# A change to a kernel

A Trainium2 kernel in Tile. Each change is traced through the code before it is run; then its result is given, and at the end why.

## The inputs

From the reference program:

~~~python
kernel_name = 'mk_decoder_postln_d4_seqx_r8_1b4884'
~~~

The reference program's inputs, by name, type and shape:

~~~text
x: float32 [128, 64, 128]
ctx_1024: float32 [128, 64, 128]
mask_BxS2_ik0: int32 [128, 64]
mask_Bx1xSxS2_bk0: bool [128, 1, 64, 64]
L0_attn_gate_w: float32 [128, 8]
L0_attn_gate_b: float32 [8]
L0_attn_w1: float32 [8, 128, 512]
L0_attn_b1: float32 [8, 512]
L0_attn_w2: float32 [8, 512, 128]
L0_attn_b2: float32 [8, 128]
L0_xattn_Wq: float32 [128, 128]
L0_xattn_bq: float32 [128]
L0_xattn_Wk: float32 [128, 128]
L0_xattn_bk: float32 [128]
L0_xattn_Wv: float32 [128, 128]
L0_xattn_bv: float32 [128]
L0_ffn_W1: float32 [512, 128]
L0_ffn_b1: float32 [512]
L0_ffn_W2: float32 [128, 512]
L0_ffn_b2: float32 [128]
L1_attn_Wq: float32 [128, 128]
L1_attn_Wk: float32 [128, 128]
L1_attn_Wv: float32 [128, 128]
L1_attn_Wo: float32 [128, 128]
L1_attn_lambda_q1: float32 [8]
L1_attn_lambda_k1: float32 [8]
L1_attn_lambda_q2: float32 [8]
L1_attn_lambda_k2: float32 [8]
L1_xattn_W_q: float32 [128, 128]
L1_xattn_W_k: float32 [128, 128]
L1_xattn_W_v: float32 [128, 128]
L1_xattn_b_v: float32 [128]
L1_xattn_W_o: float32 [128, 128]
L1_xattn_b_o: float32 [128]
L1_ffn_router_w: float32 [32, 128]
L1_ffn_router_b: float32 [32]
L1_ffn_weights1: float32 [32, 128, 32]
L1_ffn_bias1: float32 [32, 32]
L1_ffn_weights2: float32 [32, 32, 128]
L1_ffn_bias2: float32 [32, 128]
L2_attn_Wq: float32 [128, 128]
L2_attn_Wk: float32 [64, 128]
L2_attn_Wv: float32 [64, 128]
L2_attn_Wo: float32 [128, 128]
L2_attn_bo: float32 [128]
L2_xattn_q_w: float32 [128, 128]
L2_xattn_q_b: float32 [128]
L2_xattn_k_w: float32 [128, 128]
L2_xattn_k_b: float32 [128]
L2_xattn_v_w: float32 [128, 128]
L2_xattn_v_b: float32 [128]
L2_ffn_dw_kernel: float32 [128, 1, 3]
L2_ffn_dw_bias: float32 [128]
L2_ffn_pw_w: float32 [128, 128]
L2_ffn_pw_b: float32 [128]
L2_ffn_router_w: float32 [8, 128]
L2_ffn_router_b: float32 [8]
L2_ffn_expert_w: float32 [8, 128, 128]
L2_ffn_expert_b: float32 [8, 128]
L2_ffn_out_w: float32 [128, 128]
L2_ffn_out_b: float32 [128]
L2_ffn_norm_w: float32 [128]
L2_ffn_ff_down_w: float32 [32, 128]
L2_ffn_ff_down_b: float32 [32]
L2_ffn_ff_up_w: float32 [128, 32]
L2_ffn_ff_up_b: float32 [128]
L3_attn_W_qkva: float32 [384, 128]
L3_attn_gamma: float32 [128]
L3_xattn_Wq: float32 [128, 128]
L3_xattn_bq: float32 [128]
L3_xattn_Wk: float32 [128, 128]
L3_xattn_bk: float32 [128]
L3_xattn_Wv: float32 [128, 128]
L3_xattn_bv: float32 [128]
L3_xattn_Wo: float32 [128, 128]
L3_xattn_bo: float32 [128]
L3_ffn_wg: float32 [128, 8]
L3_ffn_W1: float32 [8, 128, 512]
L3_ffn_b1: float32 [8, 512]
L3_ffn_W2: float32 [8, 512, 128]
L3_ffn_b2: float32 [8, 128]
~~~

## The kernel

This version passes the check below. Parts that the changes do not touch are left out, as marked.

~~~python
import math
from contextlib import ExitStack
import numpy as np
import concourse.bass as bass
import concourse.tile as tile
from concourse import mybir
from concourse.masks import make_identity
from concourse._compat import with_exitstack
F32 = mybir.dt.float32
BF16 = mybir.dt.bfloat16
I32 = mybir.dt.int32
U8 = mybir.dt.uint8
AF = mybir.ActivationFunctionType
ALU = mybir.AluOpType
AX = mybir.AxisListType
PSUM = bass.MemoryType.PSUM
DRAM = bass.MemoryType.DRAM
P = 128
B, S, D = 128, 64, 128
NTOK = B * S
TPC = 4
CT = TPC * P
BPC = CT // S
NC = NTOK // CT
H, HD = 16, 8
FF, FK = 512, 4
E8, E32 = 8, 32
CAP = int(NTOK / E8 * 1.25) + 1
GR = 256
MOE_BATCHES = [range(0, 3), range(3, 8), range(8, 16)]
SWITCH_BATCHES = [range(0, 8), range(8, 16)]
LAMBDA_INIT = 0.8 - 0.6 * math.exp(-0.3 * 1)
LN_EPS = 1e-5
NEG = -1e30
SELBIG = float(2.0**100)
RSQRT_SEED = 1597463007.0
SPACES = {
    "wts": (8 * P, 3), "tab": (1024, 2), "h": (8 * 512, 2), "e": (2048, 2),
    "xT": (512, 2), "r": (512, 3), "qT": (512, 2), "kT": (BPC * (S + 2), 2), "o": (512, 2), "oT": (512, 2),
    "tmp": (512, 2), "t1": (320, 2), "ye": (512, 2),
}
LAYER_WEIGHTS = ["l0x", "l0f", "l1a", "l1x", "l1f", "l2a", "l2x", "l2f", "l3a", "l3x"]
def _rope_tables():
    f32 = np.float32
    inv = (1.0 / 10000.0 ** (np.arange(0, HD, 2, dtype=f32) / f32(HD))).astype(f32)
    pos = np.arange(S, dtype=f32)
    freqs = np.repeat(pos[:, None] * inv[None, :], 2, axis=-1)
    sv = ((np.arange(0, HD, 2, dtype=f32) + f32(0.4 * HD)) / f32(1.4 * HD)).astype(f32)
    power = (pos - S // 2) / f32(512.0)
    sc = (sv[None, :] ** power[:, None]).astype(f32)
    sc = np.concatenate([sc, sc], axis=-1)
    c, s = np.cos(freqs), np.sin(freqs)
    rows = [np.tile(t.T, (H, 1)) for t in (c * sc, s * sc, c * (1.0 / sc), s * (1.0 / sc))]
    return np.stack(rows, 1).astype(f32)
def _constants():
    f32 = np.float32
    p = np.arange(P)
    q, par = p % S, p // S
    k = np.arange(S)
    out = {}
    hmask = (p[:, None] // HD % 4 == np.arange(4)[None]).astype(f32)
    vm2 = (par[:, None] == np.arange(2)[None]).astype(f32)
    rev8 = np.broadcast_to(E8 - np.arange(E8), (P, E8)).astype(f32)
    rev32 = np.broadcast_to(E32 - np.arange(E32), (P, E32)).astype(f32)
    iota = np.broadcast_to(np.arange(P), (P, P)).astype(f32)
    token = (P * np.arange(NTOK // P)[None] + p[:, None]).astype(f32)
    out["small"] = np.concatenate([hmask, vm2, rev8, rev32, iota, token], 1)
    g, r = p // 32, p % 32
    at = r[:, None] + 32 * np.arange(2)[None]
    idh = (at[:, :, None] == k).astype(f32)
    keep = (k < at[:, :, None]) | ((at[:, :, None] == 0) & (k == 0))
    causal = np.where(keep, 0.0, NEG).astype(f32)
    slopes = 2.0 ** -(4 * g[:, None] + np.arange(4)[None] + 1.0)
    dist = np.abs(at[:, :, None] - k)
    alibi = -dist[:, :, None, :] * slopes[:, None, :, None]
    neg = -(r[:, None] % 16 == np.arange(16)[None]).astype(f32)
    one = (r[:, None] == np.arange(32)[None]).astype(f32)
# ... lines 78 to 91 left out
_SMALL = {}
# ... lines 93 to 96 left out
def _square(w):
    return w.reshape(P, -1, P)
def _tall(w):
    return w.reshape(-1, P, P).transpose(1, 0, 2)
_WEIGHTS = {
# ... lines 102 to 122 left out
_NBLOCKS = {"l0x": 3, "l0f": 8, "l1a": 6, "l1x": 4, "l1f": 16, "l2a": 4, "l2x": 3, "l2f": 11, "l3a": 3, "l3x": 4}
_COLS = [
# ... lines 125 to 146 left out
_ROWS = [
# ... lines 148 to 161 left out
_ROW_WIDTH = {"gateb": 8, "l1frb": 32, "l2frb": 8, "lam": 32}
def _spans(names_widths):
    at, o = {}, 0
    for n, w in names_widths:
        at[n] = (o, o + w)
        o += w
    return at, o
_COL_AT, _NCOL = _spans([(n, w) for n, w, _ in _COLS])
_ROW_AT, _NROW = _spans([(n, _ROW_WIDTH.get(n, P)) for n, _ in _ROWS])
# ... lines 171 to 188 left out
def tile_decoder(ctx: ExitStack, tc: tile.TileContext, a, out):
    nc = tc.nc
    const = ctx.enter_context(tc.tile_pool(name="const", bufs=1))
    slots = ctx.enter_context(tc.tile_pool(name="slots", bufs=1))
    space = ctx.enter_context(tc.tile_pool(name="space", bufs=2))
    sm = ctx.enter_context(tc.tile_pool(name="sm", bufs=2))
    psA = ctx.enter_context(tc.tile_pool(name="psA", bufs=5, space=PSUM))
    psB = ctx.enter_context(tc.tile_pool(name="psB", bufs=3, space=PSUM))
    dram = ctx.enter_context(tc.tile_pool(name="dram", bufs=1, space=DRAM))
    mm = nc.tensor.matmul
    V, A, G = nc.vector, nc.scalar, nc.gpsimd
# ... lines 200 to 202 left out
    def resident(name, shape, src, eng=None):
        t = const.tile(shape, F32, tag=name, name=name)
        (eng or nc.sync).dma_start(out=t, in_=src)
        return t
    def work(tag, shape=(P, 512), name=None, dt=F32):
        width, bufs = SPACES[tag]
        t = space.tile([P, width], F32, tag=tag, name=name or tag, bufs=bufs)
        n = math.prod(shape[1:])
        t = t if dt == F32 else t.bitcast(dt)
        t = t[: shape[0], :n]
        if len(shape) > 2:
            ax = "abcd"[: len(shape) - 1]
            t = t.rearrange(f"p ({' '.join(ax)}) -> p {' '.join(ax)}", **dict(zip(ax[1:], shape[2:])))
        return t
    X = [const.tile([P, TPC, D], F32, tag=f"x{c}", name=f"x{c}") for c in range(NC)]
# ... lines 218 to 221 left out
    def slot(n, shape, name):
        return slots.tile(list(shape), F32, tag=f"slot{n}", name=name)
# ... lines 224 to 227 left out
    W = {}
    def load_weights(n):
        if 0 < n < 11:
            name = LAYER_WEIGHTS[n - 1]
            parts = []
            for o in range(0, _NBLOCKS[name], 8):
                k = min(8, _NBLOCKS[name] - o)
                parts.append(work("wts", (P, k, P), f"w_{name}{o}"))
                nc.sync.dma_start(out=parts[-1], in_=a["w_" + name][:, o : o + k, :])
            W[n] = parts[0] if len(parts) == 1 else parts
    def table(name, shape, src):
        t = work("tab", shape, name)
        nc.sync.dma_start(out=t, in_=src)
        return t
    def col(n):
        return cols[:, _COL_AT[n][0] : _COL_AT[n][1]]
    def row(n):
        return rows[:, _ROW_AT[n][0] : _ROW_AT[n][1]]
    def sc(n):
        return small[:, _SMALL[n][0] : _SMALL[n][1]]
    ident = const.tile([P, P], F32, tag="ident", name="ident")
    make_identity(nc, ident)
    def bank(name):
        return psB.tile([P, 512], F32, tag="m", name=name)
    def wide(name):
        return psA.tile([P, 512], F32, tag="s", name=name)
    def transposed(src, name, bias=None, scale=None, pad=False):
        ps = bank(f"{name}_ps")
        for t in range(TPC):
            nc.tensor.transpose(ps[:, t * P : (t + 1) * P], src[:, t, :], ident)
        dst = work(name)
        if bias is not None:
            A.activation(dst, ps, AF.Identity, bias=bias)
        elif scale is not None:
            A.activation(dst, ps, AF.Identity, scale=scale)
        else:
            A.copy(dst, ps)
        return dst
    def rsqrt(v, n, name):
        y = sm.tile([P, n], F32, tag=f"rsy{n}", name=f"{name}_y")
        u = sm.tile([P, n], F32, tag=f"rsu{n}", name=f"{name}_u")
        b = sm.tile([P, n], I32, tag=f"rsb{n}", name=f"{name}_b")
        V.tensor_single_scalar(b, v.bitcast(I32), 1, ALU.logical_shift_right)
        V.tensor_scalar(y.bitcast(I32), b, -1.0, RSQRT_SEED, ALU.mult, ALU.add)
        for _ in range(3):
            V.tensor_tensor(u, y, y, ALU.mult)
            V.scalar_tensor_tensor(u, u, -0.5, v, ALU.mult, ALU.mult)
            V.scalar_tensor_tensor(y, u, 1.5, y, ALU.add, ALU.mult)
        return y
    def ln_stats(r, v):
        st = sm.tile([P, TPC, 6], F32, tag="lnst", name="lnst")
        mv = sm.tile([P, TPC, 2], F32, tag="lnmv", name="lnmv")
        for t in range(TPC):
            V.bn_stats(st[:, t, :], r[:, t, :])
        for t in range(TPC):
            V.bn_aggr(mv[:, t, :], st[:, t, :])
        V.tensor_scalar(v, mv[:, :, 1], LN_EPS, None, ALU.add)
        return mv
    def ln_apply(c, r, mv, y, store=False, on_act=False):
        if on_act:
            s = sm.tile([P, TPC], F32, tag="lns", name="lns")
            V.scalar_tensor_tensor(s, mv[:, :, 0], -1.0, y, ALU.mult, ALU.mult)
        for t in range(TPC):
            if on_act:
                A.activation(X[c][:, t, :], r[:, t, :], AF.Identity, bias=s[:, t : t + 1], scale=y[:, t : t + 1])
            else:
                G.tensor_scalar(X[c][:, t, :], r[:, t, :], mv[:, t, 0:1], y[:, t : t + 1], ALU.subtract, ALU.mult)
        if store:
            nc.sync.dma_start(out=out_v[c], in_=X[c])
    def layernorm(c, r, store=False, on_act=False):
        v = sm.tile([P, TPC], F32, tag="lnv", name="lnv")
        mv = ln_stats(r, v)
        ln_apply(c, r, mv, rsqrt(v, TPC, "ln"), store, on_act)
    def with_bias(c, name):
        xb = work("r", (P, TPC, D), "xb")
        G.tensor_tensor(xb, X[c], row(name)[:, None, :].to_broadcast([P, TPC, D]), ALU.add)
        return xb
    def add_norm(c, y, base=None):
        r = work("r", (P, TPC, D)) if base is None else base
        V.tensor_tensor(r, y.rearrange("p (t d) -> p t d", t=TPC), X[c] if base is None else base, ALU.add)
        layernorm(c, r)
    def pipelined(items, first, second):
        state = None
        for i in items:
            new = first(i)
            if state is not None:
                second(*state)
            state = (i, new)
        second(*state)
    def first_of(l, n, revn, shape, name, s=None, oh=None):
        m = sm.tile([P, 32, 1], F32, tag="fo_m", name=f"{name}_m")[:, : shape[1]]
        full = [*shape, n]
        V.tensor_reduce(m[:, :, 0], l, AX.X, ALU.max)
        if s is None:
            s = sm.tile(full, F32, tag=f"fo_s{shape[1]}_{n}", name=f"{name}_s")
            oh = sm.tile(full, F32, tag=f"fo_o{shape[1]}_{n}", name=f"{name}_o", bufs=4)
        V.tensor_tensor(s, l, m.to_broadcast(full), ALU.is_equal)
        V.tensor_tensor(s, s, sc(revn)[:, None, :].to_broadcast(full), ALU.mult)
        k = sm.tile([P, 32, 1], F32, tag="fo_k", name=f"{name}_k")[:, : shape[1]]
        V.tensor_reduce(k[:, :, 0], s, AX.X, ALU.max)
        V.tensor_tensor(oh, s, k.to_broadcast(full), ALU.is_equal)
        return oh, m
    def logits(srcT, w, n, bias, name, l=None):
        ps = bank(f"{name}_ps")
        for t in range(TPC):
            mm(ps[:, t * n : (t + 1) * n], srcT[:, t * P : (t + 1) * P], w, start=True, stop=True)
        if l is None:
            l = sm.tile([P, TPC, n], F32, tag=f"lg{n}", name=name)
        v = ps[:, : TPC * n].rearrange("p (t e) -> p t e", t=TPC)
        V.tensor_tensor(l, v, bias[:, None, :].to_broadcast([P, TPC, n]), ALU.add)
        return l
    def top2(l, name):
        full = [P, TPC, E8]
        o1, m1 = first_of(l, E8, "rev8", [P, TPC], f"{name}1")
        V.scalar_tensor_tensor(l, o1, NEG, l, ALU.mult, ALU.add)
        o2, m2 = first_of(l, E8, "rev8", [P, TPC], f"{name}2")
        d = sm.tile([P, TPC, 1], F32, tag="t2d", name=f"{name}_d")
        V.tensor_tensor(d, m1, m2, ALU.subtract)
        p = sm.tile([P, 2, TPC, 1], F32, tag="t2p", name=f"{name}_p")
        A.activation(p[:, 0], d, AF.Sigmoid)
        A.activation(p[:, 1], d, AF.Sigmoid, scale=-1.0)
        w = sm.tile(full, F32, tag="t2w", name=f"{name}_w")
        V.tensor_tensor(w, o1, p[:, 0].to_broadcast(full), ALU.mult)
        V.tensor_tensor(o2, o2, p[:, 1].to_broadcast(full), ALU.mult)
        V.tensor_tensor(w, w, o2, ALU.add)
        return w
    class Sorted:
        def __init__(s, which, top, batches, src, wg, bias, act, cap=None, store=False):
            s.which, s.top, s.batches, s.src, s.wg, s.bias, s.act, s.cap, s.store = which, top, batches, src, wg, bias, act, cap, store
            s.at, s.loaded, s.done, s.carry = {}, {}, set(), None
            s.rout = [dram.tile([s.count(b) * GR, D], F32, tag=f"{which}_rout{b}", name=f"{which}_rout{b}") for b in range(len(batches))]
            s.items = [(b, g) for b in range(len(batches)) for g in range(s.count(b))]
            s.n, s.last = 0, None
        def count(s, b):
            return (s.top * len(s.batches[b]) * CT + E8 * (GR - 1)) // GR
        def plan_steps(s, b):
            return 2 + len(s.batches[b]) * (1 + s.top)
        def plan(s, b):
            cs, K = s.batches[b], s.top
            T, G_ = len(cs) * TPC, s.count(b)
            full = [P, T, E8]
            R = [work("tab", (P, 4, T * E8), f"plan{n}") for n in range(2)]
            LG, sc_, o1, o2, ahead, ts, x, oh = (R[k // 4][:, k % 4].rearrange("p (t e) -> p t e", t=T) for k in range(8))
            for i, c in enumerate(cs):
                xT = transposed(X[c], "xT")
                ps = bank("lg_ps")
                for t in range(TPC):
                    mm(ps[:, t * E8 : (t + 1) * E8], xT[:, t * P : (t + 1) * P], col(s.wg), start=True, stop=True)
                to, l = LG[:, i * TPC : (i + 1) * TPC], ps[:, : TPC * E8].rearrange("p (t e) -> p t e", t=TPC)
                if s.bias:
                    V.tensor_tensor(to, l, row(s.bias)[:, None, :].to_broadcast([P, TPC, E8]), ALU.add)
                else:
                    V.tensor_copy(to, l)
                yield
            share = sm.tile([P, 2, 32], F32, tag=f"plw{b}", name="plw", bufs=1)[:, :K, :T]
            _, m1 = first_of(LG, E8, "rev8", [P, T], "p1", sc_, o1)
            if K == 2:
                V.scalar_tensor_tensor(LG, o1, NEG, LG, ALU.mult, ALU.add)
                _, m2 = first_of(LG, E8, "rev8", [P, T], "p2", sc_, o2)
                d = sm.tile([P, 32], F32, tag="pld", name="pld", bufs=1)[:, :T]
                V.tensor_tensor(d, m1[:, :, 0], m2[:, :, 0], ALU.subtract)
                A.activation(share[:, 0], d, AF.Sigmoid)
                A.activation(share[:, 1], d, AF.Sigmoid, scale=-1.0)
                V.tensor_tensor(oh, o1, o2, ALU.add)
            else:
                V.tensor_tensor(x, LG, m1.to_broadcast(full), ALU.subtract)
                A.activation(x, x, AF.Exp)
                V.tensor_reduce(share[:, 0], x, AX.X, ALU.add)
                V.reciprocal(share[:, 0], share[:, 0])
                oh = o1
            inn, tot = bank("in_ps"), bank("tot_ps")
            ohf = oh.rearrange("p t e -> p (t e)")
            mm(inn[:, : T * E8], sq[:, 1, :], ohf, start=True, stop=True)
            mm(tot[:, : T * E8], sq[:, 2, :], ohf, start=True, stop=True)
            yield
            V.tensor_copy(ts, tot[:, : T * E8].rearrange("p (t e) -> p t e", t=T))
            ones = x.rearrange("p t e -> p (t e)")
            V.memset(ones, 1.0)
            for e in range(E8):
                V.tensor_tensor_scan(ahead[:, :, e], ones[:, :T], ts[:, :, e], 0.0, ALU.mult, ALU.add)
            n = sm.tile([P, 3, E8], F32, tag="pln", name="pln")
            ni = sm.tile([P, E8], I32, tag="plni", name="plni")
            V.tensor_scalar(n[:, 0], ahead[:, T - 1, :], float(GR - 1), None, ALU.add)
            V.tensor_copy(ni, n[:, 0])
            V.tensor_single_scalar(ni, ni, GR.bit_length() - 1, ALU.logical_shift_right)
            V.tensor_copy(n[:, 0], ni)
            V.tensor_tensor_scan(n[:, 1], ones[:, :E8], n[:, 0], 0.0, ALU.mult, ALU.add)
            V.tensor_tensor(n[:, 2], n[:, 1], n[:, 0], ALU.subtract)
            V.tensor_scalar(n[:, 2], n[:, 2], float(GR), None, ALU.mult)
            if s.cap:
                carry = sm.tile([P, E8], F32, tag="plr", name="plr")
                if s.carry is None:
                    V.tensor_copy(carry, ahead[:, T - 1, :])
                else:
                    V.tensor_tensor(carry, ahead[:, T - 1, :], s.carry, ALU.add)
            V.tensor_tensor(ahead, ahead, ts, ALU.subtract)
            V.tensor_tensor(ahead, ahead, inn[:, : T * E8].rearrange("p (t e) -> p t e", t=T), ALU.add)
            pos = sm.tile([P, 2, 32], F32, tag="plp", name="plp", bufs=1)[:, :K, :T]
            if s.cap:
                V.tensor_tensor(sc_, o1, ahead, ALU.mult) if s.carry is None else (
                    V.tensor_tensor(sc_, ahead, s.carry[:, None, :].to_broadcast(full), ALU.add),
                    V.tensor_tensor(sc_, o1, sc_, ALU.mult),
                )
                s.carry = carry
                V.tensor_reduce(pos[:, 0], sc_, AX.X, ALU.add)
                V.tensor_scalar(pos[:, 0], pos[:, 0], float(s.cap), None, ALU.is_lt)
                V.tensor_tensor(share[:, 0], share[:, 0], pos[:, 0], ALU.mult)
            V.tensor_tensor(ahead, ahead, n[:, 2][:, None, :].to_broadcast(full), ALU.add)
            where = sm.tile([P, 2, 32], I32, tag=f"pli{b}", name="pli", bufs=1)[:, :K, :T]
            for k, o in enumerate((o1, o2)[:K]):
                V.tensor_tensor(sc_, o, ahead, ALU.mult)
                V.tensor_reduce(pos[:, k], sc_, AX.X, ALU.add)
            V.tensor_copy(where, pos)
            hl = sm.tile([P, 2, 2, 32], I32, tag="plhi", name="plhi", bufs=1)[:, :, :K, :T]
            hf = sm.tile([P, 2, 2, 32], F32, tag="plhf", name="plhf", bufs=1)[:, :, :K, :T]
            V.tensor_single_scalar(hl[:, 0], where, 7, ALU.logical_shift_right)
            V.tensor_single_scalar(hl[:, 1], where, P - 1, ALU.bitwise_and)
            V.tensor_copy(hf, hl)
            cmp = work("t1", (P, 40, E8), "plc")[:, :G_]
            V.tensor_tensor(
                cmp, n[:, 1][:, None, :].to_broadcast([P, G_, E8]), sc("iota")[:, :G_, None].to_broadcast([P, G_, E8]), ALU.is_le
            )
            gf = sm.tile([P, 40], F32, tag="plg", name="plg", bufs=1)[:, :G_]
            whose = sm.tile([P, 40], I32, tag=f"plh{b}", name="plh", bufs=1)[:, :G_]
            V.tensor_reduce(gf, cmp, AX.X, ALU.add)
            V.tensor_scalar(gf, gf, float(E8 - 1), None, ALU.min)
            V.tensor_copy(whose, gf)
            yield
            nb = 2 * G_
            tf = sm.tile([P, 80], F32, tag="pltf", name="pltf", bufs=1)[:, :nb]
            first = True
            for i in range(len(cs)):
                for k in range(K):
                    one = work("wts", (P, TPC, 2, P), "one")
                    for t in range(TPC):
                        n_ = i * TPC + t
                        V.tensor_scalar(one[:, t, 0, :], sc("iota"), hf[:, 1, k, n_ : n_ + 1], None, ALU.is_equal)
                        tok = sc("token")[:, s.first(b) + n_ : s.first(b) + n_ + 1]
                        V.tensor_scalar(one[:, t, 1, :nb], sc("iota")[:, :nb], hf[:, 0, k, n_ : n_ + 1], tok, ALU.is_equal, ALU.mult)
                    ps = bank("tok_ps")[:, :nb]
                    for t in range(TPC):
                        mm(ps, one[:, t, 0, :], one[:, t, 1, :nb], start=(t == 0), stop=(t == TPC - 1))
                    if first:
                        V.tensor_copy(tf, ps)
                    else:
                        V.tensor_tensor(tf, tf, ps, ALU.add)
                    first = False
                    if (i, k) == (len(cs) - 1, K - 1):
                        tokens = sm.tile([P, 80], I32, tag=f"plt{b}", name="plt", bufs=1)[:, :nb]
                        V.tensor_copy(tokens, tf)
                        s.at[b] = where, share, whose, tokens
                    yield
        def first(s, b):
            return s.batches[b][0] * TPC if s.src is not None and len(s.src) == 1 else 0
# ... lines 482 to 517 left out
        def output(s, n, hT):
            b, g = s.items[n]
            _, w2, v, _ = s.loaded.pop(n)
            y = bank("y")
            for i in range(2):
                for k in range(FK):
                    mm(y[:, i * P : (i + 1) * P], hT[:, k, i * P : (i + 1) * P], w2[:, k, :], start=(k == 0), stop=(k == FK - 1))
            yo = work("o", (P, 2, D), "yo")
            V.tensor_tensor(yo, y[:, :GR].rearrange("p (i d) -> p i d", i=2), v[:, FK:][:, None, :].to_broadcast([P, 2, D]), ALU.add)
            nc.sync.dma_start(out=s.rout[b][g * GR : (g + 1) * GR, :].rearrange("(i p) d -> p i d", p=P), in_=yo)
        def finish(s, b):
            where, share, _, _ = s.at[b]
            K, rows_ = s.top, s.count(b) * GR
            for i, c in enumerate(s.batches[b]):
                got = [work(tag, (P, TPC, D), "got") for tag in ("oT", "ye")[:K]]
                for t in range(TPC):
                    n = i * TPC + t
                    for k in range(K):
                        G.indirect_dma_start(
                            out=got[k][:, t, :], out_offset=None, in_=s.rout[b][:, :],
                            in_offset=bass.IndirectOffsetOnAxis(ap=where[:, k, n : n + 1], axis=0), bounds_check=rows_ - 1, oob_is_err=False,
                        )
                yield
                r = work("r", (P, TPC, D))
                for t in range(TPC):
                    n = i * TPC + t
                    V.scalar_tensor_tensor(r[:, t, :], got[0][:, t, :], share[:, 0, n : n + 1], X[c][:, t, :], ALU.mult, ALU.add)
                    if K == 2:
                        V.scalar_tensor_tensor(r[:, t, :], got[1][:, t, :], share[:, 1, n : n + 1], r[:, t, :], ALU.mult, ALU.add)
                layernorm(c, r, store=s.store, on_act=True)
                s.done.add(c)
                yield
        def all_groups(s):
            nb = len(s.batches)
            for n in range(2):
                s.fetch(n)
            for b in range(nb):
# ... lines 555 to 563 left out
                for g in range(total):
                    if s.n + 2 < len(s.items):
                        s.fetch(s.n + 2)
                    hT = s.hidden(s.n)
                    if s.last:
                        s.output(*s.last)
                    s.last = (s.n, hT)
                    s.n += 1
                    while done < -(-todo * (g + 1) * 6 // (total * 5)):
                        next(aside, None)
                        done += 1
                for _ in aside:
                    pass
            s.output(*s.last)
    moe = Sorted("l0", 2, MOE_BATCHES, [a["x"]], "gatew", "gateb", AF.Gelu_apprx_tanh)
    moe_end = moe.finish(len(MOE_BATCHES) - 1)
    def moe_top2():
        for _ in moe.plan(0):
            pass
        moe.all_groups()
    def moe_done(c):
        next(moe_end, None)
        next(moe_end, None)
        while c not in moe.done:
            next(moe_end)
    CTX = [None] * NC
    def load_context():
        for g in range(0, NC, 8):
            t = work("h", (P, 8 * TPC, D), "cin")
            for c in range(8):
                nc.sync.dma_start(out=t[:, c * TPC : (c + 1) * TPC, :], in_=c_in[g + c])
            for c in range(8):
                ps = bank("ctx_ps")
                for k in range(TPC):
                    nc.tensor.transpose(ps[:, k * P : (k + 1) * P], t[:, c * TPC + k, :], ident)
                CTX[g + c] = slot(g + c, (P, 512), f"ctx{g + c}")
                (A.copy if c % 2 else V.tensor_copy)(CTX[g + c], ps)
    def projected(w, srcT, name, bias=None):
        ps = bank(f"{name}_ps")
        mm(ps, w, srcT, start=True, stop=True)
        t = work(name)
        if bias is None:
            A.copy(t, ps)
        else:
            A.activation(t, ps, AF.Identity, bias=bias)
        return t
    def xattn_single():
        w = W[1]
        scale = 1.0 / math.sqrt(D)
        def scores(c):
# ... lines 614 to 618 left out
            s = psA.tile([P, TPC, S], F32, tag="s", name="s1_ps")
# ... lines 620 to 632 left out
            m = sm.tile([P, TPC, 1], F32, tag="m1", name="m1")
# ... lines 634 to 637 left out
            den = sm.tile([P, TPC], F32, tag="den1", name="den1")
# ... lines 639 to 661 left out
    def ffn_ternary():
        w = W[2]
        wt = work("tab", (P, 2, FK, P), "tern")
        for n in range(2):
            src = w[:, 4 * n : 4 * n + 4, :].rearrange("p k m -> p (k m)")
            t = work("tmp", (P, 512), "absw")
            s = sm.tile([P, 1], F32, tag="terns", name="terns")
# ... lines 669 to 681 left out
        def hidden(c):
            xT = transposed(X[c], "xT")
            xb = with_bias(c, "l0fb2")
            hT = work("h", (P, FK, 512), "hT")
            for k in range(0, FK, 2):
                ps = [wide("h_ps") for _ in range(2)]
                for j in range(2):
                    mm(ps[j], wt[:, 0, k + j, :], xT, start=True, stop=True)
                for j in range(2):
                    A.activation(hT[:, k + j, :], ps[j], AF.Gelu, bias=col("l0fb1")[:, k + j : k + j + 1])
            return hT, xb
        def output(c, state):
            hT, xb = state
            y = bank("y")
            for t in range(TPC):
                for k in range(FK):
                    mm(y[:, t * P : (t + 1) * P], hT[:, k, t * P : (t + 1) * P], wt[:, 1, k, :], start=(k == 0), stop=(k == FK - 1))
            add_norm(c, y, xb)
        pipelined(range(NC), hidden, output)
    half = const.tile([P, 816], BF16, tag="half", name="half")
# ... lines 702 to 705 left out
    identh = const.tile([P, P], BF16, tag="identh", name="identh")
    V.tensor_copy(identh, ident)
    VX = [const.tile([P, BPC * 8 * 34], F32, tag=f"vx{n}", name=f"vx{n}") for n in range(2)]
    def rows32(t, g):
        return t[32 * g : 32 * g + 32]
    def mha(prepare, wv, finish, mask=None, diff=False):
# ... lines 712 to 715 left out
        vxs = [v[:, : BPC * 8 * wide_v].rearrange("p (b n w) -> p b n w", b=BPC, n=8) for v in VX]
        for v in vxs:
            G.memset(v, 0.0)
            for i in range(2):
                G.tensor_copy(v[:, :, :, 2 * dh + i], sc("vm2")[:, i : i + 1, None].to_broadcast([P, BPC, 8]))
        def expanded(x, n, eb):
            for h in range(4):
                mine = sc("hmask")[:, h : h + 1]
                dst = eb[:, n, h, :]
                if h < 2:
                    A.activation(dst, x, AF.Identity, scale=mine)
                else:
                    (G if h == 2 else V).tensor_scalar(dst, x, mine, None, ALU.mult)
        def load(c):
            st[c] = {}
            st[c]["steps"] = prepare(c, st[c])
        def project(c):
            s = st[c]
            s["eb"] = work("h", (P, 2, 4, 512), "eb")
            for n in range(2):
                x = s["steps"](n)
                s["qk"[n]] = x
                expanded(x, n, s["eb"])
        def project_v(c):
            src, vx = st[c]["src"], vxs[c % 2]
            per = dh * 8
            ps = [bank("v_ps") for _ in range(BPC * per // 512)]
            nb = 512 // per
            for b in range(BPC):
                for i in range(2):
                    w = wv if diff else wv.rearrange("p (n i d) -> p i n d", n=8, i=2)[:, i]
                    mm(
                        ps[b // nb][i * S : (i + 1) * S, b % nb * per : (b % nb + 1) * per],
                        src[:, b * S : (b + 1) * S], w, start=True, stop=True,
                    )
            for n, v in enumerate(ps):
                for i in range(2):
                    q = slice(i * S, (i + 1) * S)
                    A.copy(
                        vx[q, n * nb : (n + 1) * nb, :, i * dh : (i + 1) * dh],
                        v[q].rearrange("p (b n d) -> p b n d", b=nb, n=8),
                    )
        def scores(c, hf):
            s = st[c]
            if hf == 0:
                s["m"] = sm.tile([P, 4, TPC, 4], F32, tag="m64", name="m64")
            ps = [wide(f"s{g}_ps") for g in range(4)]
            more = mask is not None
            for u in range(2):
                for j in range(2):
                    b = slice((4 * hf + 2 * u + j) * S, (4 * hf + 2 * u + j + 1) * S)
                    for g in range(4):
                        mm(
                            ps[g][j * S : (j + 1) * S, u * 256 : (u + 1) * 256].rearrange("p (h k) -> p h k", h=4),
                            rows32(s["q"], g)[:, b], rows32(s["eb"], g)[:, 1, :, b],
                            start=(u == 0), stop=(u == 1 and not more), skip_group_check=True,
                        )
            if more:
                mask(c, hf, ps, None)
            for g in range(4):
                V.tensor_reduce(
                    s["m"][:, g, 2 * hf : 2 * hf + 2, :].rearrange("p t h -> p (t h)"),
                    ps[g].rearrange("p (n k) -> p n k", k=S), AX.X, ALU.max,
                )
        def split_maxima(c):
            s = st[c]
            m = s["m"].rearrange("p g t h -> p g (t h)")
            hl = s["hl"] = sm.tile([P, 4, 2, 16], BF16, tag="hl", name="hl")
            V.tensor_copy(hl[:, :, 0, :], m)
            V.tensor_tensor(hl[:, :, 1, :], m, hl[:, :, 0, :], ALU.subtract)
        def maxima(c):
            s = st[c]
            ps = bank("mT_ps").bitcast(BF16)[:, :P]
            nc.tensor.transpose(ps, s["hl"].rearrange("p g n t -> p (g n t)"), identh)
            s["mT"] = sm.tile([P, P], BF16, tag="mT", name="mT")
            V.tensor_copy(s["mT"], ps)
        def weights(c, hf):
            s = st[c]
            ps = [wide(f"t{g}_ps") for g in range(4)]
            for u in range(2):
                for j in range(2):
                    b = slice((4 * hf + 2 * u + j) * S, (4 * hf + 2 * u + j + 1) * S)
                    for i in range(2):
                        for g in range(4):
                            mm(
                                ps[g][i * S : (i + 1) * S].rearrange("p (u a j q) -> p u a j q", u=2, a=2, j=2)[:, u, :, j, :],
                                rows32(s["k"], g)[:, b], rows32(s["eb"], g)[:, 0, i::2, b],
                                start=(u == 0 and j == 0), stop=False, skip_group_check=True,
                            )
            if mask is not None:
                mask(c, hf, None, ps)
            for u in range(2):
                for a_ in range(2):
                    for i in range(2):
                        n = 4 * (2 * hf + u) + 2 * a_ + i
                        for g in range(4):
                            mm(
                                ps[g][i * S : (i + 1) * S, (2 * u + a_) * P : (2 * u + a_ + 1) * P],
                                rows32(half, g)[:, 768 + n : 769 + n].to_broadcast([32, S]), rows32(s["mT"], g),
                                start=False, stop=(u == 1 and a_ == 1), skip_group_check=True,
                            )
            e = work("e", (P, 4, 512))
            for g in range(4):
                A.activation(e[:, g, :], ps[g], AF.Exp, scale=scale)
            s["e"] = s.get("e", []) + [e]
        def values(c, hf):
            s = st[c]
            if hf == 0:
                s["o"] = work("o", (P, TPC, D))
                s["tmp"] = work("ye", (P, 2, 8, 2, 16), "dtmp") if diff else None
            e, o, vx = s["e"][hf], s["o"], vxs[c % 2]
            ev = e.rearrange("p g (u a j q) -> p g u a j q", u=2, a=2, j=2)
            n_t = 1 if diff else 2
            for u0 in range(0, 2, n_t):
                ps = bank("av_ps")
                av = ps[:, : n_t * 8 * wide_v].rearrange("p (n w) -> p n w", w=wide_v)
                for u in range(u0, u0 + n_t):
                    for n in range(8):
                        for j in range(2):
                            mm(
                                av[j * S : (j + 1) * S, 8 * (u - u0) + n, :], ev[:, n // 2, u, n % 2, j, :],
                                vx[:, 2 * (2 * hf + u) + j, n, :], start=True, stop=True,
                            )
                rc = sm.tile([P, 8 * n_t, 2], F32, tag=f"rc{n_t}", name="rc")
                V.reciprocal(rc, av[:, :, 2 * dh :])
                src = av[:, :, : 2 * dh].rearrange("p n (i d) -> p n i d", i=2)
                t = 2 * hf + u0
                if diff:
                    V.tensor_scalar(rc[:, :, 1], rc[:, :, 1], nlam, None, ALU.mult)
                    d = s["tmp"][:, u0]
                    V.tensor_tensor(d, src, rc[:, :, :, None].to_broadcast([P, 8, 2, dh]), ALU.mult)
                    G.tensor_tensor(o[:, t, :].rearrange("p (n d) -> p n d", n=8), d[:, :, 0, :], d[:, :, 1, :], ALU.add)
                else:
                    dst = o[:, t : t + 2, :].rearrange("p t (n i d) -> p (t n) i d", n=8, i=2)
                    V.tensor_tensor(dst, src, rc[:, :, :, None].to_broadcast([P, 16, 2, dh]), ALU.mult)
        nlam = lam_neg() if diff else None
        on = range(NC)
        for c in range(-2, NC + 1):
            last = finish(c - 1, st[c - 1]) if c - 1 in on else iter(())
            if c in on:
                weights(c, 0)
            if c + 2 in on:
                load(c + 2)
            if c - 1 in on:
                values(c - 1, 1)
            if c + 1 in on:
                scores(c + 1, 0)
            next(last, None)
            if c + 1 in on:
                project_v(c + 1)
            if c in on:
                weights(c, 1)
                values(c, 0)
            if c + 1 in on:
                scores(c + 1, 1)
                split_maxima(c + 1)
            if c + 2 in on:
                project(c + 2)
            next(last, None)
            if c + 1 in on:
                maxima(c + 1)
            for _ in last:
                pass
            st.pop(c - 1, None)
    def out_projected(c, o, wo, bv=None, base=None, after=None):
        oT = transposed(o, "oT", bias=bv)
        xb = base() if base else None
        yield
        y = bank("y")
        for t in range(TPC):
            mm(y[:, t * P : (t + 1) * P], oT[:, t * P : (t + 1) * P], wo, start=True, stop=True)
        yield
        add_norm(c, y, xb)
        if after:
            after(c)
    def lam_neg():
        t = sm.tile([P, 2, HD], F32, tag="lamt", name="lamt")
        s = const.tile([P, 2], F32, tag="lams", name="lams")
        l = row("lam").rearrange("p (s n d) -> p s n d", s=2, n=2)
        V.tensor_tensor(t, l[:, 0], l[:, 1], ALU.mult)
        V.tensor_reduce(s, t, AX.X, ALU.add)
        A.activation(s, s, AF.Exp)
        n = const.tile([P, 1], F32, tag="nlam", name="nlam")
        V.tensor_tensor(n, s[:, 1:2], s[:, 0:1], ALU.subtract)
        V.tensor_scalar(n, n, -LAMBDA_INIT, None, ALU.add)
        return n
    def attn_diff():
        w = W[3]
        ps = bank("rot_ps")
        rot = work("tab", (P, 2, P), "wrot")
        for n in range(2):
            mm(ps[:, n * P : (n + 1) * P], w[:, 4 + n, :], sq[:, 0, :], start=True, stop=True)
        V.tensor_copy(rot, ps[:, : 2 * P].rearrange("p (n m) -> p n m", n=2))
        def rotated(xT, n):
            name = "qk"[n] + "T"
            full = [P, BPC, S]
            t = []
            for k, wk in enumerate((w[:, n, :], rot[:, n, :])):
                ps = bank(f"{name}_ps{k}")
                mm(ps, wk, xT, start=True, stop=True)
                d = work("tmp" if k else name, full, f"{name}{k}")
                V.tensor_tensor(d, ps.rearrange("p (b s) -> p b s", b=BPC), rope[:, 2 * n + k, None, :].to_broadcast(full), ALU.mult)
                t.append(d)
            G.tensor_tensor(t[0], t[0], t[1], ALU.add)
            return t[0].rearrange("p b s -> p (b s)")
        def prepare(c, s):
            xT = s["src"] = transposed(X[c], "xT")
            return lambda n: rotated(xT, n)
        def finish(c, s_):
            o = s_["o"]
            s = work("tmp", (P, TPC, D), "sq")
            V.tensor_tensor(s, o, o, ALU.mult)
            ms = sm.tile([P, TPC * 8], F32, tag="ms32", name="ms32")
            V.tensor_reduce(ms, s.rearrange("p t (h d) -> p (t h) d", h=8), AX.X, ALU.add)
            V.tensor_scalar(ms, ms, 1.0 / 16, 1e-5, ALU.mult, ALU.add)
            y = rsqrt(ms, TPC * 8, "rms")
            V.tensor_scalar(y, y, 1.0 - LAMBDA_INIT, None, ALU.mult)
            ov = o.rearrange("p t (h d) -> p (t h) d", h=8)
            V.tensor_tensor(ov, ov, y[:, :, None].to_broadcast([P, TPC * 8, 16]), ALU.mult)
            yield from out_projected(c, o, w[:, 3, :])
        mha(prepare, w[:, 2, :], finish, diff=True)
    def cross(w, bq, bk):
        def prepare(c, s):
            xT = transposed(X[c], "xT")
            s["src"] = CTX[c]
            return lambda n: (
                projected(w[:, 1, :], CTX[c], "kT", None if bk is None else col(bk)) if n
                else projected(w[:, 0, :], xT, "qT", None if bq is None else col(bq))
            )
        return prepare
    def everywhere(keys, other=False):
        def add(c, hf, s, t):
            for h in range(2):
                rows = idh[:, h, :]
                for x in range(2):
                    for g in range(4):
                        q = slice(x * S, (x + 1) * S)
                        if s:
                            k = rows32(keys, g)[:, h]
                            if not other:
                                mm(s[g][q], rows32(rows, g), k.to_broadcast([32, 8, S]), start=False, stop=(h == 1), skip_group_check=True)
                            else:
                                for u in range(2):
                                    mm(s[g][q, u * 256 : (u + 1) * 256], rows32(rows, g), k.rearrange("p h k -> p (h k)"), start=False, stop=(h == 1), skip_group_check=True)
                        elif not other:
                            mm(t[g][q], rows32(keys, g)[:, h, 0, :], rows32(rows, g)[:, None, :].to_broadcast([32, 8, S]), start=False, stop=False, skip_group_check=True)
                        else:
                            for u in range(2):
                                k = rows32(keys, g)[:, h, x::2, None, :].to_broadcast([32, 2, 2, S])
                                mm(t[g][q, u * 256 : (u + 1) * 256], rows32(rows, g), k, start=False, stop=False, skip_group_check=True)
        return add
    def xattn_causal():
        w = W[4]
        mha(
            cross(w, None, None), w[:, 2, :],
            lambda c, s: out_projected(c, s["o"], w[:, 3, :], bv=col("l1xbv"), base=lambda: with_bias(c, "l1xbo")),
            mask=everywhere(half[:, 128:256].rearrange("p (n h k) -> p n h k", n=2, h=1)),
        )
    def attn_alibi():
        w = W[6]
        def prepare(c, s):
            xT = s["src"] = transposed(X[c], "xT")
            return lambda n: projected(w[:, n, :], xT, "qk"[n] + "T")
        mha(
            prepare, w[:, 2, :],
            lambda c, s: out_projected(c, s["o"], w[:, 3, :], base=lambda: with_bias(c, "l2abo")),
            mask=everywhere(half[:, 256:768].rearrange("p (n h k) -> p n h k", n=2, h=4), other=True),
        )
    def xattn_padded():
        pi = work("tab", (P, 4, S), "padi", I32)
        for g in range(4):
            nc.sync.dma_start(out=pi[32 * g : 32 * g + 32], in_=a["kpad"].rearrange("(n r) k -> r n k", n=4))
        pad = work("t1", (P, 4, S), "padb", BF16)
        V.tensor_scalar(pad, pi, 0.0, NEG, ALU.is_gt, ALU.mult)
        one = work("tab", (P, 32, S // 2), "oneb").bitcast(BF16).rearrange("p a b -> p (a b)").rearrange("p (r k) -> p r k", r=32)
        V.tensor_copy(one, half[:, 784:816, None].to_broadcast([P, 32, S]))
        def mask(c, hf, s, t):
            for u in range(2):
                for j in range(2):
                    b = BPC * c + 4 * hf + 2 * u + j
                    if s:
                        for g in range(4):
                            mm(
                                s[g][j * S : (j + 1) * S, u * 256 : (u + 1) * 256],
                                rows32(one, g)[:, b % 32, :], rows32(pad, g)[:, b // 32, None, :].to_broadcast([32, 4, S]),
                                start=False, stop=(u == 1), skip_group_check=True,
                            )
                        continue
                    for i in range(2):
                        for g in range(4):
                            mm(
                                t[g][i * S : (i + 1) * S].rearrange("p (u a j q) -> p u a j q", u=2, a=2, j=2)[:, u, :, j, :],
                                rows32(pad, g)[:, b // 32, :], rows32(one, g)[:, b % 32, None, :].to_broadcast([32, 2, S]),
                                start=False, stop=False, skip_group_check=True,
                            )
        def finish(c, s):
            r = with_bias(c, "l2xbv")
            G.tensor_tensor(r, s["o"], r, ALU.add)
            yield
            layernorm(c, r)
        mha(cross(W[7], "l2xbq", "l2xbk"), W[7][:, 2, :], finish, mask=mask)
    def xattn_masked():
        w = W[10]
        rows_of = a["amask"].rearrange("(c b n r) k -> c r b n k", b=BPC, n=2, r=32)
        store = {}
        begin = cross(w, "l3xbq", "l3xbk")
        def prepare(c, s):
            m = work("t1", (P, BPC, 2, S // 4), "mu").bitcast(U8).rearrange("p b n k -> p (b n k)").rearrange("p (b n k) -> p b n k", b=BPC, n=2)
            for g in range(4):
                nc.sync.dma_start(out=m[32 * g : 32 * g + 32], in_=rows_of[c])
            then = begin(c, s)
            def step(n):
                if n == 0:
                    f = work("ye", (P, BPC, 2, S // 2), "mf").bitcast(BF16).rearrange("p b n k -> p (b n k)")
                    f = store[c] = f.rearrange("p (b n k) -> p b n k", b=BPC, n=2)
                    V.tensor_scalar(f, m, 0.0, NEG, ALU.is_equal, ALU.mult)
                return then(n)
            return step
        def mask(c, hf, s, t):
            f = store[c]
            for h in range(2):
                for u in range(2):
                    for j in range(2):
                        b = 4 * hf + 2 * u + j
                        if s:
                            for g in range(4):
                                mm(
                                    s[g][j * S : (j + 1) * S, u * 256 : (u + 1) * 256],
                                    rows32(idh, g)[:, h, :], rows32(f, g)[:, b, h, None, :].to_broadcast([32, 4, S]),
                                    start=False, stop=(h == 1 and u == 1), skip_group_check=True,
                                )
                            continue
                        for i in range(2):
                            for g in range(4):
                                mm(
                                    t[g][i * S : (i + 1) * S].rearrange("p (u a j q) -> p u a j q", u=2, a=2, j=2)[:, u, :, j, :],
                                    rows32(f, g)[:, b, h, :], rows32(idh, g)[:, h, None, :].to_broadcast([32, 2, S]),
                                    start=False, stop=False, skip_group_check=True,
                                )
        mha(
            prepare, w[:, 2, :],
            lambda c, s: out_projected(c, s["o"], w[:, 3, :], bv=col("l3xbv"), base=lambda: with_bias(c, "l3xbo"), after=kept),
            mask=mask,
        )
    def ffn_routed():
        w = W[5]
        sel = work("tab", (P, 2, P), "selh", BF16)
        self32 = work("tmp", (P, 2, P), "sel32")
        nc.sync.dma_start(out=self32, in_=a["c_sel"])
        V.tensor_copy(sel, self32)
        b2 = work("tab", (P, D), "l1fb2")
        nc.sync.dma_start(out=b2[:E32], in_=a["l1b2"])
        st = {}
        def choose(c):
            xT = transposed(X[c], "xT")
            full = (P, TPC, E32)
            l = logits(xT, col("l1fr"), E32, row("l1frb"), "lg32", work("t1", full, "lg32"))
            oh, _ = first_of(l, E32, "rev32", [P, TPC], "rt", work("tmp", full, "rt_s"), work("o", full, "rt_o"))
            o = work("oT", (P, TPC, 4, E32), "oh4")
            V.tensor_copy(o, oh[:, :, None, :].to_broadcast([P, TPC, 4, E32]))
            st[c] = xT, o
        def spread(c):
            xT, o = st[c]
            ps = bank("oh_ps")
            for t in range(TPC):
                nc.tensor.transpose(ps[:, t * P : (t + 1) * P], o[:, t].rearrange("p g e -> p (g e)"), ident)
            ohT = work("qT", name="ohT")
            A.copy(ohT, ps)
            ohm = work("kT", name="ohm", dt=BF16)
            V.tensor_scalar(ohm, ps, -1.0, None, ALU.add)
            st[c] = xT, ohT, ohm
        def hidden(c):
            xT, _, ohm = st[c]
            hT = work("h", (P, 8, 512), "hT8")
# ... lines 1090 to 1099 left out
        def output(c, hT):
            ohT = st.pop(c)[1]
            y = bank("y")
            for t in range(TPC):
                q = slice(t * P, (t + 1) * P)
                for k in range(8):
                    mm(y[:, q], hT[:, k, q], w[1][:, k, :], start=(k == 0), stop=False)
                mm(y[:, q], ohT[:E32, q], b2[:E32], start=False, stop=True)
            r = work("r", (P, TPC, D))
            rf = r.rearrange("p t d -> p (t d)")
            V.scalar_tensor_tensor(rf, y, 0.0, X[c].rearrange("p t d -> p (t d)"), ALU.max, ALU.add)
            layernorm(c, r)
# ... lines 1112 to 1120 left out
    def ffn_conv():
# ... lines 1122 to 1148 left out
        def expert(ce):
            c, e = ce
            if e == 0:
                begin(c)
            ps = wide("ye_ps")
            mm(ps, w[(1 + e) // 8][:, (1 + e) % 8, :], st[c][0], start=True, stop=True)
            ye = work("ye")
            A.activation(ye, ps, AF.Silu, bias=col("l2fbe")[:, e : e + 1])
            return ye
        def combine(ce, ye):
            c, e = ce
            _, acc, rw = st[c]
            z = bank("z")
            for t in range(TPC):
                q = slice(t * P, (t + 1) * P)
                mm(z[:, q], ye[:, q], w[1][:, 1, :], start=True, stop=True)
            for t in range(TPC):
                V.scalar_tensor_tensor(acc[:, t, :], z[:, t * P : (t + 1) * P], rw[:, t, e : e + 1], acc[:, t, :], ALU.mult, ALU.add)
            if e == E8 - 1:
                end(c)
        def end(c):
# ... lines 1170 to 1172 left out
            ms = sm.tile([P, TPC], F32, tag="ms4", name="ms4")
# ... lines 1174 to 1191 left out
    def attn_scan():
        w = W[9]
        xs, hs, rs = {}, {}, {}
        def project(c):
            xT = transposed(xs.pop(c), "xT", scale=col("gamma"))
            q = bank("q_ps")
            mm(q, w[:, 0, :], xT, start=True, stop=True)
            ps = [wide("kva_ps") for _ in range(2)]
            for k in range(2):
                mm(ps[1 - k], w[:, 2 - k, :], xT, start=True, stop=True)
            g = work("qT", name="gate")
            A.activation(g, ps[1], AF.Sigmoid)
            G.memset(g.rearrange("p (b s) -> p b s", b=BPC)[:, :, 0:1], 0.0)
            h = hs[c] = work("kT", name="scan")
            V.tensor_tensor_scan(h, g, ps[0], 0.0, ALU.mult, ALU.add)
            V.tensor_tensor(h, h, q, ALU.mult)
        def recalled(c):
            h = hs.pop(c)
            y = bank("y")
            for t in range(TPC):
                q = slice(t * P, (t + 1) * P)
                nc.tensor.transpose(y[:, q], h[:, q], ident)
            r = rs[c] = work("r", (P, TPC, D))
            V.tensor_tensor(r, y.rearrange("p (t d) -> p t d", t=TPC), X[c], ALU.add)
        def squares(c):
            s = xs[c] = work("tmp", (P, TPC, D), "sq")
            A.activation(s, X[c], AF.Square)
        squares(0)
        for i in range(NC + 3):
            v = sm.tile([P, 2, TPC], F32, tag="lnv2", name="lnv2")
# ... lines 1222 to 1246 left out
    XD = [dram.tile([len(cs) * CT, D], F32, tag=f"xd{b}", name=f"xd{b}") for b, cs in enumerate(SWITCH_BATCHES)]
    switch = Sorted("l3", 1, SWITCH_BATCHES, XD, "wg", None, AF.Gelu, cap=CAP, store=True)
    switch_begin = switch.plan(0)
    def kept(c):
        for b, cs in enumerate(SWITCH_BATCHES):
            if c in cs:
                dst = XD[b][(c - cs[0]) * CT : (c - cs[0] + 1) * CT, :].rearrange("(t p) d -> p t d", p=P)
                nc.sync.dma_start(out=dst, in_=X[c])
        if c > SWITCH_BATCHES[0][-1]:
            for _ in range(3):
                next(switch_begin, None)
    def ffn_switch():
        for _ in switch_begin:
            pass
        switch.all_groups()
        for _ in switch.finish(len(SWITCH_BATCHES) - 1):
            pass
    steps = [
        moe_top2, xattn_single, ffn_ternary, attn_diff, xattn_causal, ffn_routed,
# ... lines 1266 to 1272 left out
def kernel(**inputs):
    import concourse.bacc as bacc
    from concourse.bass_utils import run_bass_kernel_spmd as run
    nc = bacc.Bacc("TRN2", target_bir_lowering=False, num_devices=1)
    arrays = {f"in_{n}_dram": v for n, v in _laid_out(inputs).items()}
    aps = {
        n[3:-5]: nc.dram_tensor(n, v.shape, mybir.dt.from_np(v.dtype), kind="ExternalInput").ap() for n, v in arrays.items()
    }
    out = nc.dram_tensor("out_0_dram", (NTOK, D), F32, kind="ExternalOutput").ap()
# ... lines 1282 to 1286 left out
~~~

## The check

Each version is built for the chip and then run in the instruction-level simulator with its race detector on. The run must end, and the outputs must be finite and agree with the reference within bounds. A version can fail by a data race, a semaphore race, a deadlock, NaN or inf, wrong values, a read of memory that it has not written, or a refusal by the build. The simulator fills memory that was never written with NaN and refuses most reads of bytes that still belong to an earlier tile. Tile gives a tile its slot at its first write; tiles of one tag take their slots in the order in which the code first writes them, while other ready work may be reordered; a deadlock over slots is found when the kernel is built.

## Change 1, to the kernel above

~~~diff
--- before.py
+++ after.py
@@ -1,5 +1,5 @@
 import math
-from contextlib import ExitStack
+from contextlib import ExitStack, nullcontext
 import numpy as np
 import concourse.bass as bass
 import concourse.tile as tile
@@ -395,11 +395,11 @@
                 V.tensor_reduce(share[:, 0], x, AX.X, ALU.add)
                 V.reciprocal(share[:, 0], share[:, 0])
                 oh = o1
+            yield
             inn, tot = bank("in_ps"), bank("tot_ps")
             ohf = oh.rearrange("p t e -> p (t e)")
             mm(inn[:, : T * E8], sq[:, 1, :], ohf, start=True, stop=True)
             mm(tot[:, : T * E8], sq[:, 2, :], ohf, start=True, stop=True)
-            yield
             V.tensor_copy(ts, tot[:, : T * E8].rearrange("p (t e) -> p t e", t=T))
             ones = x.rearrange("p t e -> p (t e)")
             V.memset(ones, 1.0)
@@ -788,7 +788,7 @@
             ps = bank("mT_ps").bitcast(BF16)[:, :P]
             nc.tensor.transpose(ps, s["hl"].rearrange("p g n t -> p (g n t)"), identh)
             s["mT"] = sm.tile([P, P], BF16, tag="mT", name="mT")
-            V.tensor_copy(s["mT"], ps)
+            return V.tensor_copy(s["mT"], ps).ins
         def weights(c, hf):
             s = st[c]
             ps = [wide(f"t{g}_ps") for g in range(4)]
@@ -872,10 +872,9 @@
             if c + 2 in on:
                 project(c + 2)
             next(last, None)
-            if c + 1 in on:
-                maxima(c + 1)
-            for _ in last:
-                pass
+            with tc.issue_after(maxima(c + 1)) if c + 1 in on else nullcontext():
+                for _ in last:
+                    pass
             st.pop(c - 1, None)
     def out_projected(c, o, wo, bv=None, base=None, after=None):
         oT = transposed(o, "oT", bias=bv)
@@ -1011,6 +1010,7 @@
         def finish(c, s):
             r = with_bias(c, "l2xbv")
             G.tensor_tensor(r, s["o"], r, ALU.add)
+            yield
             yield
             layernorm(c, r)
         mha(cross(W[7], "l2xbq", "l2xbk"), W[7][:, 2, :], finish, mask=mask)
~~~

### Trace

1. Hunks in order.
- Import: adds `nullcontext`.
- `plan`: the `yield` moves from after the two matmuls to before `inn, tot = bank(...)`. Touches `psB` tag "m" (3 slots), the "tab" tiles `R`, `share`.
- `maxima`: returns `.ins` of the VectorE copy from PSUM into `mT` (tag "mT", 2 slots).
- `mha` loop: the remainder of `last` is traced inside `tc.issue_after(maxima(c + 1))`. This adds NoSync edges on VectorE and no semaphores.
- `xattn_padded.finish`: a second `yield` before `layernorm(c, r)`. Touches tag "r" (3 slots), `X[c]`, "lnv", "lnst", "lnmv".

2. Does the moved `yield` change the step count? `plan_steps` is `2 + len * (1 + top)`. The yields are `len` in the logits loop, one moved, one after `whose` and `len*K` in the token loop. For batch 1 of the MoE that is 5 + 2 + 10 = 17 = 2 + 5·3. The count is unchanged.

3. Do `inn` and `tot` crowd tag "m"? Before, both were written and then held across the `yield`, leaving one slot for interleaved work. Now the matmuls, `V.tensor_copy(ts, tot...)` and `V.tensor_tensor(ahead, ahead, inn...)` all lie in one segment with no other `bank` call between them. At most two of three slots are held, over a shorter span.

4. Is `ohf` still valid after the `yield`? `oh` (K = 2) or `o1` (K = 1) is a view of `R[1]` or `R[0]`, written before the `yield` by `V.tensor_tensor(oh, o1, o2, ALU.add)` or by `first_of`. `R[0]` and `R[1]` stay live until the last `sc_`, `ahead` and `x` accesses in the following segment, which already lay after this `yield`. The two "tab" slots are held for the same span. `m1` and `m2` are last read before the `yield`.

5. Timing of `switch_begin`. Batch 0 has 8 + 2 + 8 = 18 yields. `kept` advances 3 per chunk for c = 8..15. At c = 8 and 9 it runs logits 0–5. At c = 10 it runs logits 6, 7 and the selection segment. At c = 11 it runs the matmuls through `whose`, then two token steps. The plan ends at c = 14. Only the two matmuls shift, from `kept(10)` to `kept(11)`. `all_groups` and `fetch` are partly left out, so their interleaving is not traced.

6. Is the conditional well formed? `A if cond else nullcontext()` evaluates `maxima(c + 1)` only when `c + 1 in on`. For c = -2 it is skipped and `last` is empty. For c = -1 and 0, `maxima` runs and `last` is empty. For c = 1..14 both are present. For c = 15 and 16, `nullcontext` wraps finish(14) and finish(15). `maxima` runs on the same trips as before, and `mT` is written before `weights(c + 1, 0)` reads it. The printed lines do not show the definition of `.ins`, so its existence is unconfirmed.

7. Can the new edges form a data cycle? Every edge points from the `mT` copy to VectorE instructions traced later. The copy needs the transpose, which needs `hl` from `split_maxima(c + 1)`, which needs `scores(c + 1, 1)`. All of these are traced earlier and none reads the output of `add_norm`, `layernorm` or `kept`.

8. Can they form a slot cycle? Take c = 5 with `out_projected(4)`. The order of "m" tiles is `av_ps` from `values(5, 0)`, the `project(7)` banks, `y`, then `mT_ps`. `y` is released by `V.tensor_tensor(r, y..., ...)` in `add_norm`, which now follows the `mT` copy. `mT_ps` therefore needs a slot while `y` is held. The other two slots belong to earlier tiles, freed by `A.copy`, `A.activation`, the `rotated` multiplies or the VectorE reads of `av_ps` in `values`, none of them inside the block. With `bufs=3` a slot comes free. The `mT` slot of chunk 6 is that of chunk 4, last read in `weights(4, 1)` on trip 4. `hl` of chunk 6 reuses chunk 4's slot, freed by an earlier transpose. `xb` holds one "r" slot, while earlier "r" tiles are released by layernorms of earlier trips. The cycle does not close.

9. `kept` inside the block. Its `xT_ps`, `lg_ps`, `in_ps`, `tot_ps` and `tok_ps` come after `mT_ps` in code order. Their VectorE readers wait on a copy that needs none of them. At c = 11, `y`, `inn` and `tot` fill at most three slots, and `add_norm` frees `y` without depending on the plan.

10. The extra `yield` in the padded `finish`. The first `next` makes `r`, after `values(c - 1, 1)` has written `o`. The second `next` is now empty, and the drain loop runs `layernorm`. On the last trip, c = 16, the loop still drains finish(15). `r` lives slightly longer, but one "r" tile is made per trip against three slots. `X[c - 1]` is read by `with_bias` first and written by `ln_apply` afterwards, under tracked dependencies. `project(c + 2)` does not touch it.

11. Weighing. No arithmetic, shape or operand changes, and the writes of `oh`, `mT` and `r` are identified in steps 4, 6 and 10. The riskiest new ordering is `y` held until after the `mT` copy, which `psB = ... bufs=3` closes as traced in step 8. The remaining risks are a build error on `.ins` or a slot cycle through lines left out, and neither is shown by the printed code. The version is expected to pass.

Verdict before the run: it passes the check (chance of passing: 88 in 100).

### Result

The version passed the check.

## Why change 1 passed

A near version deadlocked:

~~~text
DeadlockException: Deadlock detected!
Tile xb_53241 (needed by I-53242, InstTensorTensor from kernel.py::303) is waiting for a slot of tag 'r' of pool 'space' (bufs=3); all of that tag's slots are held by xb_51484, xb_52123, xb_52719.
Tile mT_ps_51762 (needed by I-51763, InstMatmult from kernel.py::789) is waiting for a slot of tag 'm' of pool 'psB' (bufs=3); all of that tag's slots are held by in_ps_51231, tot_ps_51232, y_51757.
Tile t1_ps_52145 (needed by I-52149, InstMatmult from kernel.py::800) is waiting for a slot of tag 's' of pool 'psA' (bufs=5); all of that tag's slots are held by t0_ps_51874, t0_ps_52144, t1_ps_51875, t2_ps_51876, t3_ps_51877.
[cut]
~~~

From that version to this one:

~~~diff
--- before.py
+++ after.py
@@ -396,9 +396,9 @@
                 V.reciprocal(share[:, 0], share[:, 0])
                 oh = o1
+            yield
             inn, tot = bank("in_ps"), bank("tot_ps")
             ohf = oh.rearrange("p t e -> p (t e)")
             mm(inn[:, : T * E8], sq[:, 1, :], ohf, start=True, stop=True)
             mm(tot[:, : T * E8], sq[:, 2, :], ohf, start=True, stop=True)
-            yield
             V.tensor_copy(ts, tot[:, : T * E8].rearrange("p (t e) -> p t e", t=T))
             ones = x.rearrange("p t e -> p (t e)")
~~~

The risk is tag "m" of `psB` (`bufs=3`) under `tc.issue_after(maxima(c + 1))`. That block puts the VectorE instructions of the rest of `finish` behind the copy out of `mT_ps`. One of them is the `add_norm` read that frees `y`, so `mT_ps` must get a slot while `y` holds one.

In the near version the `yield` follows the two matmuls. `in_ps` and `tot_ps` are written in one `kept` call, `kept(10)`, and read in the next, by `V.tensor_copy(ts, tot...)` and the add of `inn` into `ahead`. Those readers also sit behind the copy. The message shows the cycle: `mT_ps_51762` waits for "m", held by `in_ps_51231, tot_ps_51232, y_51757`. The waits of `xb_53241` and `t1_ps_52145` likely follow from it. The build gave no program.

The rule comes from the code and the message: a tile cannot get a slot when every holder's release is ordered behind that tile's reader.

With `yield` before `inn, tot = bank("in_ps"), bank("tot_ps")`, both banks are written after `mT_ps` in code order and read in the same segment. `y` is then the only holder tied to the copy, and the other two slots come free. The original kernel had the late `yield` but no edge, so `add_norm` could free `y` first.

On a chip. No chip run of this version is shown, and a pass in the simulator leaves that open.

The trace in hindsight. Steps 3, 8 and 9 together decided it: `inn` and `tot` no longer cross a `yield`, so `mT_ps` finds a slot beside `y`. Step 11 is false in "which `psB = ... bufs=3` closes": the near version deadlocked with `bufs=3`, and the closing line is the moved `yield`. Step 8 ran trip 5 only, where `kept` advances no plan, and never tied the two hunks together. Step 9 came closest: it places `in_ps` and `tot_ps` after `mT_ps` in code order, which holds only because the `yield` moved. The counts hold: 17 yields, 18 yields, matmuls moved from `kept(10)` to `kept(11)`. Step 5 is one call late in "The plan ends at c = 14": 18 yields at 3 per call put the last traced instruction in `kept(13)`, and `kept(14)` only exhausts the generator. Step 5 left `all_groups` and `fetch` untraced as left-out lines, and step 6 left `.ins` unconfirmed. The pass settles both for this build.

To carry over. When an ordering edge puts a tile's releasing read behind a later tile of the same tag, count the slots of that tag on every kind of trip, including tiles that a generator holds across a `yield`. One slot must come free through readers that are not ordered behind that later tile's reader.
